# A change to a kernel

A Trainium2 kernel in raw Bass. Each change is traced through the code before it is run; then its result is given, and at the end why.

## The inputs

From the reference program:

~~~python
kernel_name = 'mk_xattn_ffn_d2_seqx_r8_35ece4'
~~~

The reference program's inputs, by name, type and shape:

~~~text
x: float32 [16, 128, 128]
ctx_1024: float32 [16, 120, 128]
L0_xattn_Wq: float32 [128, 128]
L0_xattn_bq: float32 [128]
L0_xattn_Wk: float32 [128, 128]
L0_xattn_bk: float32 [128]
L0_xattn_Wv: float32 [128, 128]
L0_xattn_bv: float32 [128]
L0_xattn_Wo: float32 [128, 128]
L0_xattn_bo: float32 [128]
L0_xattn_w1: float32 [64, 3]
L0_xattn_b1: float32 [64]
L0_xattn_w2: float32 [64, 64]
L0_xattn_b2: float32 [64]
L0_xattn_w3: float32 [1, 64]
L0_xattn_b3: float32 [1]
L0_ffn_norm_scale: float32 [128]
L0_ffn_w_router: float32 [8, 128]
L0_ffn_w_up: float32 [8, 512, 128]
L0_ffn_w_down: float32 [8, 128, 256]
L1_xattn_Wq: float32 [8, 128, 128]
L1_xattn_bq: float32 [8, 128]
L1_xattn_Wk: float32 [8, 128, 128]
L1_xattn_bk: float32 [8, 128]
L1_xattn_Wv: float32 [8, 128, 128]
L1_xattn_bv: float32 [8, 128]
L1_xattn_Wc: float32 [128, 1024]
L1_xattn_bc: float32 [128]
L1_ffn_router_w: float32 [128, 8]
L1_ffn_router_b: float32 [8]
L1_ffn_W1: float32 [8, 128, 64]
L1_ffn_b1: float32 [8, 64]
L1_ffn_W2: float32 [8, 64, 128]
L1_ffn_b2: float32 [8, 128]
~~~

## The kernel

This version passes the check below. Parts that the changes do not touch are left out, as marked.

~~~python
import math
from contextlib import ExitStack
import numpy as np
import concourse.bass as bass
from concourse import mybir
F32 = mybir.dt.float32
F32R = mybir.dt.float32r
BF16 = mybir.dt.bfloat16
U32 = mybir.dt.uint32
ALU = mybir.AluOpType
ACT = mybir.ActivationFunctionType
AX_X = mybir.AxisListType.X
P = 128
NB, LQ, LK, D = 16, 128, 120, 128
H0, DK0 = 16, 8
DH0 = 64
# ... lines 17 to 25 left out
X_GROUPS = 4
# ... lines 27 to 59 left out
def software_pipeline(eng, stages, n=NB, peel=4):
    assert all(lag <= peel - 2 for lag, _ in stages) and (n - peel) % 2 == 0
    def step(b, parity):
        for lag, stage in stages:
            if not isinstance(b, int) or 0 <= b - lag < n:
# ... lines 65 to 79 left out
def reused(eng, sem, b, per=1):
    if not isinstance(b, int) or b >= 2:
        eng.wait_ge(sem, (b - 1) * per)
def build(nc, cols, t, out):
    with ExitStack() as ctx:
# ... lines 85 to 92 left out
        psum = ctx.enter_context(nc.psum_tensor("psum", [P, 8, 512], F32))
# ... lines 94 to 101 left out
        x = sb("x", [P, NB, D])
        ctxT = sb("ctxT", [P, NB, LK])
        qT, (vo_hi, vo_lo) = shared("qT", [P, NB, LQ], [("vo_hi", [P, H1, D], F32R), ("vo_lo", [P, H1, D], F32R)])
# ... lines 105 to 107 left out
        v0 = sb("v0", [LK, NB, D])
# ... lines 109 to 121 left out
        w4T = sb("w4T", [P, 4, D])
        upT = sb("upT", [P, NE * UP_TILES, P])
        dnT = sb("dnT", [P, NE * DN_TILES, D])
        routerT = sb("routerT", [P, NE])
        w1f = sb("w1f", [P, 3, DH0])
        w1T = sb("w1T", [3, DH0])
        w2T = sb("w2T", [DH0, DH0])
        w3c = sb("w3c", [DH0, P])
        qk1 = sb("qk1", [P, H1, D])
        vo1 = sb("vo1", [P, H1, D])
# ... lines 132 to 134 left out
        bout1 = sb("bout1", [1, D])
        router1 = sb("router1", [P, NE])
        ew1 = sb("ew1", [P, NE, F1])
        ew2 = sb("ew2", [P, H1_TILES, D])
        b2rows = sb("b2rows", [P, D])
# ... lines 140 to 143 left out
        bo0 = sb("bo0", [1, D])
        bout0 = sb("bout0", [1, D])
        bc1 = sb("bc1", [1, D])
# ... lines 147 to 149 left out
        nat0 = sb("nat0", [P, 5, D])
        wsm = sb("wsm", [P, 3 + DH0 + DH0])
# ... lines 152 to 156 left out
        mean0 = sb("mean0", [P, NB, 2])
        rstd0 = sb("rstd0", [P, NB])
        xn = sb("xn", [P, 2, D])
        xnT = sb("xnT", [P, 2, LQ])
        work, (gm_hi, gm_lo, gT_hi, gT_lo, _, up_lo) = shared("work", [P, 13552], [
            ("gm_hi", [P, SEQS, LQ], F32R), ("gm_lo", [P, SEQS, LQ], F32R), ("gT_hi", [P, P], F32R),
            ("gT_lo", [P, P], F32R), ("work_head", [P, 9456 - 2 * SEQS * LQ - 2 * P], F32),
            ("up_lo", [P, NE * UP_TILES, P], F32R)])
# ... lines 165 to 167 left out
        upN = area(W_UP, 4096).rearrange("p (t d) -> p t d", d=D)
# ... lines 169 to 172 left out
        wa, (_, up_hi, _, rows_r, _) = shared("wa", [P, 8688], [
            ("wa_head", [P, 3328], F32), ("up_hi", [P, NE * UP_TILES, P], F32R), ("wa_rows", [P, H1_TILES * P], F32),
            ("rows_r", [P, H1_TILES, P], F32R), ("wa_rest", [P, 8688 - 3328 - 4096 - 2 * H1_TILES * P], F32)])
        kexp = wa[:, 0:3840].rearrange("p (z h k) -> p z h k", z=2, h=H0)
        prob = wa[:, 3840:7680].rearrange("p (z h k) -> p z h k", z=2, h=H0)
        craw = wa[0:LK, 7680:7936].rearrange("p (z d) -> p z d", z=2)
        xc = wa[:, 7936:8432].rearrange("p (z c) -> p z c", z=2)
        qs = wa[:, 8432:8688].rearrange("p (z q) -> p z q", z=2)
        mrow = wa[:, 0:H0 * LQ].bitcast(BF16).rearrange("p (z c) -> p z c", z=2)
        vpad = wa[0:LK, 2048:3328].rearrange("p (z g c) -> p z g c", z=2, g=4)
# ... lines 183 to 201 left out
        h1 = wa[:, 0:1024].rearrange("p (z c) -> p z c", z=2)
        b2blk = wa[:, 1024:1536].rearrange("p (s d) -> p s d", s=SEQS)
        yacc = wa[:, 1536:2048].rearrange("p (s d) -> p s d", s=SEQS)
        hg = area(2048, 2048).rearrange("p (m c) -> p m c", m=H1_TILES)
        expert_rows = wa[:, 7424:7936].rearrange("p (m c) -> p m c", m=H1_TILES)
# ... lines 207 to 222 left out
        ld_x = [sem(f"ld_x{g}") for g in range(X_GROUPS)]
        consts_set = sem("consts_set")
        w0_ps, w0_sb = sem("w0_ps"), sem("w0_sb")
        wt_ps, wt_act, wt_dve = sem("wt_ps"), sem("wt_act"), sem("wt_dve")
        f_dve, f_pe, mlp_pe, mlp_act, temp_dve, l1_pe, l1_dve = (
            sem(n) for n in ("f_dve", "f_pe", "mlp_pe", "mlp_act", "temp_dve", "l1_pe", "l1_dve"))
        ln0_st, ln0_ag, ln0_eps, ln0_r = sem("ln0_st"), sem("ln0_ag"), sem("ln0_eps"), sem("ln0_r")
# ... lines 230 to 253 left out
        def _(sp):
            first = [
# ... lines 256 to 264 left out
                (wsm[0:DH0, 0:3], t["L0_xattn_w1"]),
                (wsm[0:DH0, 3:3 + DH0], t["L0_xattn_w2"]),
                (wsm[0:1, 3 + DH0:3 + 2 * DH0], t["L0_xattn_w3"]),
# ... lines 268 to 277 left out
            small_loads = [
                (b1c[0:DH0], t["L0_xattn_b1"].rearrange("(p c) -> p c", c=1)),
                (b2c[0:DH0], t["L0_xattn_b2"].rearrange("(p c) -> p c", c=1)),
# ... lines 281 to 350 left out
        WC_GROUPS = range(12, 14)
        N_GROUPS = 18
        RING_W = 4
        ACT_GROUPS = 9
        def weight_copies(ns, eng, groups):
            for g in groups:
                eng.wait_ge(wt_ps, g + 1)
                src = psum[:, g % RING_W, :].rearrange("p (i d) -> p i d", d=D)
                if g < ACT_GROUPS:
                    ns.copy(weight_groups()[g][0], src).then_inc(wt_act, 1)
                else:
                    ns.tensor_copy(weight_groups()[g][0], src).then_inc(wt_dve, 1)
        def group_copied(eng, g):
            if g < ACT_GROUPS:
                eng.wait_ge(wt_act, g + 1)
            else:
                eng.wait_ge(wt_dve, g - ACT_GROUPS + 1)
# ... lines 368 to 372 left out
        def _(act):
            for g in range(X_GROUPS):
                act.dma_start(x[:, 4 * g:4 * g + 4, :], t["x"][4 * g:4 * g + 4].rearrange("b t d -> t b d")
                              ).then_inc(ld_x[g], 16)
# ... lines 377 to 390 left out
            def a_values(b, z):
                act.wait_ge(a_qkv, b + 1)
                nc.scalar.copy(v0[:, b, :], psum[0:LK, 2, 0:D]).then_inc(a_v, 1)
# ... lines 394 to 407 left out
            weight_copies(nc.scalar, act, range(ACT_GROUPS))
            act.wait_ge(ld_w, 16 * N_W)
            act.wait_ge(mlp_pe, 1)
            nc.scalar.activation(small[0:DH0, 6, :], psum[0:DH0, 4, 0:BH], ACT.Gelu, bias=b1c[0:DH0]
                                 ).then_inc(mlp_act, 1)
            act.wait_ge(mlp_pe, 2)
            nc.scalar.activation(small[0:DH0, 7, :], psum[0:DH0, 5, 0:BH], ACT.Gelu, bias=b2c[0:DH0]
# ... lines 415 to 446 left out
            act.wait_ge(wt_dve, N_GROUPS - ACT_GROUPS)
# ... lines 448 to 451 left out
            def c_slot(g, e):
# ... lines 453 to 456 left out
                if isinstance(g, int) and g == 0:
# ... lines 458 to 488 left out
            def e_slot(g, m):
                v = g * H1_TILES + m
                act.wait_ge(e_h, v + 1)
                if not isinstance(v, int) or v >= 2:
# ... lines 493 to 497 left out
        def _(pool):
# ... lines 499 to 507 left out
            for g in range(X_GROUPS):
                of = slice(4 * g, 4 * g + 4)
                pool.wait_ge(ln0_ag, g + 1)
                nc.gpsimd.tensor_scalar(rstd0[:, of], mean0[:, of, 1], LN_EPS, None, ALU.add).then_inc(ln0_eps, 1)
# ... lines 512 to 523 left out
                nc.gpsimd.tensor_copy(rowneg[:, bass.ds(b * H0, H0)], negmax[:, z, :]).then_inc(a_nkeep, 1)
            def a_expand(b, z):
                pool.wait_ge(a_k, b + 1)
                reused(pool, a_s, b, 2)
                nc.gpsimd.tensor_tensor(kexp[:, z], kT[:, b, :].unsqueeze(1).to_broadcast([P, H0, LK]),
                                        headscale.unsqueeze(2).to_broadcast([P, H0, LK]), ALU.mult
                                        ).then_inc(a_kexp, 1)
            software_pipeline(pool, [(1, a_keep_context), (1, a_expand), (1, a_keep), (3, a_keep_max)], peel=6)
            def tail_rstd(ph):
                s, per = tails[ph], 6 if ph == "b" else 2
                def run(b, z):
                    pool.wait_ge(s["ag"], b + 1)
                    reused(pool, s["xr" if ph == "b" else "xn"], b)
                    r = [rstd[:, z, i:i + 1] for i in range(4)]
                    var = mv[:, z, 1:2]
                    nc.gpsimd.tensor_tensor(r[0], var, eps[:, 1:2], ALU.add).then_inc(s["pool"], 1)
                    pool.wait_ge(s["pool"], b * per + 1)
                    nc.gpsimd.tensor_tensor(r[1], r[0], half_power, ALU.pow).then_inc(s["pool"], 1)
                    if ph == "b":
                        pool.wait_ge(s["pool"], b * per + 2)
                        nc.gpsimd.tensor_tensor(r[2], r[1], r[1], ALU.mult).then_inc(s["pool"], 1)
                        pool.wait_ge(s["pool"], b * per + 3)
                        nc.gpsimd.tensor_tensor(r[0], r[2], var, ALU.mult).then_inc(s["pool"], 1)
                        pool.wait_ge(s["pool"], b * per + 4)
                        nc.gpsimd.tensor_tensor(r[2], r[0], eps[:, 2:3], ALU.add).then_inc(s["pool"], 1)
                        pool.wait_ge(s["pool"], b * per + 5)
                        nc.gpsimd.tensor_tensor(r[3], r[2], half_power, ALU.pow).then_inc(s["pool"], 1)
                return run
            def tail_keep(ph):
                s = tails[ph]
                def run(b, z):
                    pool.wait_ge(s["ev"], b + 1)
                    if ph != "c":
                        nc.gpsimd.tensor_copy(x_hi[:, b, :], xnT[:, z, :]).then_inc(x_rounded[ph], 1)
                        pool.wait_ge(x_rounded[ph], b + 1)
                        nc.gpsimd.tensor_tensor(x_lo[:, b, :], xnT[:, z, :], x_hi[:, b, :].bitcast(F32), ALU.subtract
                                                ).then_inc(s["keep"], 1)
                    else:
                        nc.gpsimd.tensor_copy(xT[:, b, :], xnT[:, z, :]).then_inc(s["keep"], 1)
                return run
            def b_stage(b, z):
                reused(pool, b_s, b, 2)
                nc.gpsimd.tensor_copy(ktS[:, z, :], kT[:, b, :]).then_inc(b_kt, 1)
                reused(pool, b_od, b)
                nc.gpsimd.tensor_copy(
                    vpad[:, z].rearrange("p g (i c) -> p g i c", c=40)[:, :, :, 0:DK0],
                    v0[:, b, :].rearrange("p (g i j) -> p g i j", g=4, j=DK0)).then_inc(b_v, 1)
            pool.wait_ge(a_s, 2 * NB)
            pool.wait_ge(a_bn, 2 * NB)
            pool.wait_ge(a_xc, NB)
            nc.gpsimd.memset(wa[:, 0:H0 * LQ], 0.0).then_inc(mrow_zero, 1)
            nc.gpsimd.memset(vpad[:, :, :, :], 0.0).then_inc(consts_set, 1)
            pool.wait_ge(consts_set, 6)
            pool.wait_ge(l1_pe, 2)
            def b_split(b, z):
                tiles = bass.ds(b * 2, 2)
                pool.wait_ge(b_hi, b + 1)
                nc.gpsimd.tensor_tensor(up_lo[:, tiles, :], upT[:, tiles, :], up_hi[:, tiles, :].bitcast(F32), ALU.subtract
                                        ).then_inc(b_lo, 1)
            software_pipeline(pool, [(0, b_stage), (3, tail_rstd("b")), (2, b_split), (5, tail_keep("b"))], peel=8)
            def c_tails(g):
                for stage, sq in ((tail_rstd, 0), (tail_rstd, 1), (tail_rstd, 2), (tail_keep, 0), (tail_rstd, 3),
                                  (tail_keep, 1), (tail_keep, 2), (tail_keep, 3)):
                    stage("c")(g * SEQS + sq, sq % 2)
            c_tails(0)
            pool.wait_ge(rounded, 3)
            nc.gpsimd.tensor_tensor(vo_lo[:, :, :], vo1[:, :, :], vo_hi[:, :, :].bitcast(F32), ALU.subtract
                                    ).then_inc(halved, 1)
            nc.gpsimd.tensor_tensor(w1_lo[:, :], ew1.rearrange("p n f -> p (n f)"), w1_hi[:, :].bitcast(F32), ALU.subtract
                                    ).then_inc(halved, 1)
            with pool.Fori(1, GROUPS) as g:
                c_tails(g)
            def d_stage(b, z):
                reused(pool, d_vwp, b)
                nc.gpsimd.tensor_copy(c_hi[:, z, :], ctxT[:, b, :]).then_inc(d_chi, 1)
                nc.gpsimd.tensor_copy(cS[:, z, :], ctxT[:, b, :]).then_inc(d_chi, 1)
                pool.wait_ge(d_chi, b * 2 + 2)
                nc.gpsimd.tensor_tensor(c_lo[:, z, :], cS[:, z, :], c_hi[:, z, :].bitcast(F32), ALU.subtract
                                        ).then_inc(d_cs, 1)
            software_pipeline(pool, [(2, d_stage), (4, tail_rstd("d")), (6, tail_keep("d"))], peel=8)
# ... lines 604 to 609 stand in the diff
            nc.vector.tensor_copy(w1T[:, :], psum[0:3, 4, 8:8 + DH0]).then_inc(w0_sb, 1)
# ... lines 611 to 630 stand in the diff
                n = len(carriers)
                carriers.append(sem(f"carried{n}"))
                def stats_wait(b, *waits):
                    for s, v in waits + ((carriers[n], b),):
                        if not isinstance(v, int) or v > 0:
                            dve.wait_ge(s, v)
# ... lines 637 to 642 stand in the diff
                nc.vector.tensor_scalar(xn[:, z, :], x[:, b, :], mean0[:, b, 0:1], rstd0[:, bass.ds(b, 1)],
                                        ALU.subtract, ALU.mult).then_inc(a_xn, 1)
            def a_rowmax(half):
                def run(b, z):
                    dve.wait_ge(a_s, b * 2 + half + 1)
                    if half == 0:
                        reused(dve, a_exp, b, 2)
                        reused(dve, a_nkeep, b)
                    nc.vector.tensor_reduce(
                        negmax[:, z, half * HALF0:(half + 1) * HALF0].rearrange("p (a h) -> p a h", a=2),
                        psum[:, 3 + 2 * half:5 + 2 * half, 0:4 * LK].rearrange("p a (h k) -> p a h k", k=LK),
                        AX_X, ALU.max, negate=True).then_inc(a_neg, 1)
                return run
            def a_stats(half):
                stats_wait = carrier()
                def run(b, z):
                    stats_wait(b, (a_exp, b * 2 + half + 1))
                    for h in range(half * HALF0, (half + 1) * HALF0):
                        s = nc.vector.bn_stats(bnout[:, bass.ds(b * H0 + h, 1), :].rearrange("p a s -> p (a s)"),
                                               prob[:, z, h, :])
                    s.then_inc(a_bn, 1)
                return run
            software_pipeline(dve, [(0, a_norm), (4, a_stats(0)), (3, a_rowmax(0)), (4, a_stats(1)), (3, a_rowmax(1))], peel=6)
            dve.wait_ge(a_nkeep, NB)
            dve.wait_ge(a_k, NB)
            dve.wait_ge(a_bn, 2 * NB)
            mean_e, m2_e, mean_o, m2_o = (bnout[:, :, i] for i in (1, 2, 4, 5))
            HALF_KEYS = LK // 2
            nc.vector.tensor_tensor(small[:, 0, :], mean_e, mean_o, ALU.add)
            nc.vector.tensor_tensor(small[:, 1, :], mean_e, mean_o, ALU.subtract)
            nc.vector.tensor_tensor(small[:, 5, 0:NB], qsum[:, :], ksum[:, :], ALU.mult).then_inc(f_dve, 1)
            dve.wait_ge(f_dve, 1)
            nc.vector.tensor_tensor(small[:, 2, :], small[:, 0, :], small[:, 0, :], ALU.mult)
            nc.vector.tensor_tensor(small[:, 3, :], small[:, 1, :], small[:, 1, :], ALU.mult)
            nc.vector.tensor_tensor(small[:, 4, :].rearrange("p (b h) -> p b h", b=NB),
                                    small[:, 5, 0:NB].unsqueeze(2).to_broadcast([P, NB, H0]),
                                    headmask.unsqueeze(1).to_broadcast([P, NB, H0]), ALU.mult).then_inc(f_dve, 1)
            dve.wait_ge(f_dve, 2)
            nc.vector.scalar_tensor_tensor(out=small[:, 1, :], in0=small[:, 3, :], scalar=HALF_KEYS / 2.0, in1=m2_e,
                                           op0=ALU.mult, op1=ALU.add)
            nc.vector.reciprocal(small[:, 0, :], small[:, 2, :]).then_inc(f_dve, 1)
            dve.wait_ge(f_dve, 3)
            nc.vector.tensor_tensor(small[:, 3, :], small[:, 1, :], m2_o, ALU.add).then_inc(f_dve, 1)
            dve.wait_ge(f_dve, 4)
            nc.vector.scalar_tensor_tensor(out=small[:, 2, :], in0=small[:, 3, :],
                                           scalar=1.0 / ((LK - 1) * HALF_KEYS ** 2), in1=small[:, 0, :],
                                           op0=ALU.mult, op1=ALU.mult).then_inc(f_dve, 1)
            dve.wait_ge(ld_w, 16 * N_W)
            nc.vector.tensor_tensor(bqk[:, :], bqk1[:, 0], bqk1[:, 1], ALU.mult).then_inc(l1_dve, 1)
            weight_copies(nc.vector, dve, range(ACT_GROUPS, N_GROUPS - 3))
            dve.wait_ge(mlp_pe, 3)
            nc.vector.tensor_scalar(small[:, 0, :], psum[:, 4, 256:512], b3c, LOG_T_MIN, ALU.add, ALU.max
                                    ).then_inc(temp_dve, 1)
# ... lines 696 to 702 stand in the diff
            nc.vector.tensor_tensor(small[:, 3, :].rearrange("p (b h) -> p b h", b=NB),
                                    invt.rearrange("p (b h) -> p b h", b=NB),
                                    headmask.unsqueeze(1).to_broadcast([P, NB, H0]), ALU.mult).then_inc(temp_dve, 1)
            dve.wait_ge(temp_dve, 4)
            nc.vector.tensor_reduce(invtT[:, :], small[:, 3, :].rearrange("p (b h) -> p b h", b=NB), AX_X, ALU.add
                                    ).then_inc(temp_dve, 1)
            dve.wait_ge(mlp_pe, 4)
            turned = psum[:, 5, 0:BH].rearrange("p (a q) -> p a q", a=2)
            nc.vector.tensor_copy(mparts[:, :, 0, :], turned).then_inc(temp_dve, 1)
# ... lines 712 to 717 stand in the diff
            nc.vector.tensor_copy(ubias[:, :], psum[:, 6, 2 * H1:3 * H1]).then_inc(l1_dve, 1)
            nc.vector.tensor_copy(bout1[:, :], psum[0:1, 6, 256:256 + D]).then_inc(l1_dve, 1)
            def b_scale(b, z):
                reused(dve, b_qexp, b, 2)
                nc.vector.tensor_scalar(qsc[:, z, :], qT[:, b, :], invtT[:, bass.ds(b, 1)], None, ALU.mult
                                        ).then_inc(b_qsc, 1)
            def b_expand(half):
                def run(b, z):
                    dve.wait_ge(b_qsc, b + 1)
                    reused(dve, b_s, b, 2)
                    heads = slice(half * HALF0, (half + 1) * HALF0)
                    nc.vector.tensor_tensor(qexp[:, z, heads, :],
                                            qsc[:, z, :].unsqueeze(1).to_broadcast([P, HALF0, LQ]),
                                            headmask[:, heads].unsqueeze(2).to_broadcast([P, HALF0, LQ]), ALU.mult
                                            ).then_inc(b_qexp, 1)
                return run
            def b_recip(b, z):
                dve.wait_ge(b_od, b + 1)
                reused(dve, b_oT, b)
                nc.vector.reciprocal(rden[:, z, :], psum[:, 4, LQ:2 * LQ]).then_inc(b_rden, 1)
            def b_norm(b, z):
                dve.wait_ge(b_rden, b + 1)
                reused(dve, b_y, b)
                nc.vector.tensor_tensor(oT[:, z, :], psum[:, 4, 0:LQ], rden[:, z, :], ALU.mult).then_inc(b_oT, 1)
            def b_residual(b, z):
                dve.wait_ge(b_y, b + 1)
                nc.vector.tensor_tensor(x[:, b, :], psum[:, 5, 0:D], x[:, b, :], ALU.add).then_inc(b_x1, 1)
            def tail_stats(ph, ready):
                s, stats_wait = tails[ph], carrier()
                def run(b, z, count=None):
                    stats_wait(b, (ready, b + 1 if count is None else count), (s["ag"], b - 1))
                    nc.vector.bn_stats(bn6[:, z, :], x[:, b, :]).then_inc(s["bn"], 1)
                return run
            def tail_aggr(ph):
                s, stats_wait, pool_per = tails[ph], carrier(), 6 if ph == "b" else 2
                def run(b, z):
                    stats_wait(b, (s["bn"], b + 1), (s["pool"], (b - 1) * pool_per), (s["xn"], b - 1))
                    nc.vector.bn_aggr(mv[:, z, :], bn6[:, z, :]).then_inc(s["ag"], 1)
                return run
            def tail_norm(ph):
                s, pool_per = tails[ph], 6 if ph == "b" else 2
                def run(b, z):
                    dve.wait_ge(s["pool"], (b + 1) * pool_per)
                    reused(dve, s["tp"], b)
                    if ph == "b":
                        reused(dve, s["xr"], b)
                    i = nc.vector.tensor_scalar(xn[:, z, :], x[:, b, :], mv[:, z, 0:1], rstd[:, z, 1:2],
                                                ALU.subtract, ALU.mult)
                    i.then_inc(s["xn"], 1)
                return run
            def tail_rms(b, z):
                s = tails["b"]
                dve.wait_ge(s["xn"], b + 1)
                nc.vector.tensor_scalar(xr[:, z, :], xn[:, z, :], rstd[:, z, 3:4], None, ALU.mult).then_inc(s["xr"], 1)
                nc.vector.tensor_tensor(x[:, b, :], x[:, b, :], xn[:, z, :], ALU.add).then_inc(b_x, 1)
            software_pipeline(dve, [(0, b_scale), (4, tail_norm("b")), (0, b_expand(0)), (4, tail_rms),
                                    (3, b_residual), (0, b_expand(1)), (3, tail_stats("b", b_x1)), (2, b_recip),
                                    (3, tail_aggr("b")), (2, b_norm)], peel=8)
            def route(n, logits, bias):
                at = n * R_COUNT
                count = [at]
                def done(ins):
                    count[0] += 1
                    ins.then_inc(r_dve, 1)
                def after_all():
                    dve.wait_ge(r_dve, count[0])
                if bias is None:
                    done(nc.vector.tensor_copy(lg[:, :, :], logits))
                else:
                    done(nc.vector.tensor_tensor(lg[:, :, :], logits, bias.unsqueeze(1).to_broadcast([P, NB, NE]),
                                                 ALU.add))
                after_all()
                for b in range(NB):
                    i = nc.vector.max(mx8[:, b, :], lg[:, b, :])
                done(i)
                after_all()
                for b in range(NB):
                    i = nc.vector.max_index(ix8[:, b, :], mx8[:, b, :], lg[:, b, :])
                done(i)
                done(nc.vector.tensor_tensor(rt[:, 0, :], mx8[:, :, 1], mx8[:, :, 0], ALU.subtract))
# ... lines 798 to 821 left out
            def c_hidden(g, e):
                u = g * NE + e
                for j in range(DN_TILES):
# ... lines 825 to 827 left out
                    if not isinstance(u, int) or u >= 2:
# ... lines 829 to 831 left out
            def c_accumulate(g, e):
# ... lines 833 to 836 left out
                for sq in range(SEQS):
                    b = g * SEQS + sq
                    i = nc.vector.scalar_tensor_tensor(out=x[:, b, :], in0=psum[:, 4 + e % 2, sq * D:(sq + 1) * D],
# ... lines 840 to 850 left out
            def c_slot(g, e):
                c_hidden(g, e)
                if isinstance(g, int) and g == 0 and e == ROUTE_SLOT:
# ... lines 854 to 856 left out
                elif not isinstance(g, int) or g:
                    c_accumulate(g - 1, NE - 1)
                if not isinstance(g, int) or g:
# ... lines 860 to 900 left out
            def d_residual(b, z):
                dve.wait_ge(d_y, b + 1)
                nc.vector.tensor_tensor(x[:, b, :], psum[:, BANK_TAIL, 128:128 + D], x[:, b, :], ALU.add
# ... lines 904 to 923 left out
            def e_mask(g):
                if not isinstance(g, int) or g:
# ... lines 926 to 931 left out
            def e_residual(g):
                dve.wait_ge(e_y, g + 1)
                if not isinstance(g, int) or g:
# ... lines 935 to 938 left out
            def e_slot(g, m):
                v = g * H1_TILES + m
                if m == 0:
                    e_mask(g)
                    if not isinstance(g, int) or g:
# ... lines 944 to 951 left out
        def _(pe):
            def turn(dst, src, k):
                return nc.tensor.transpose(dst, src, ident[0:k, 0:k])
            pe.wait_ge(ld_first, 16 * N_FIRST)
            for i in range(4):
                m = turn(psum[:, 0, i * D:(i + 1) * D], nat0[:, i, :], P)
            m.then_inc(w0_ps, 1)
            pe.wait_ge(consts_set, 5)
            turn(psum[:, 4, 0:NE], nat0[0:NE, 4, :], NE)
            turn(psum[0:3, 4, 8:8 + DH0], wsm[0:DH0, 0:3], DH0)
            turn(psum[0:DH0, 4, 128:128 + DH0], wsm[0:DH0, 3:3 + DH0], DH0)
            nc.tensor.matmul(psum[0:DH0, 4, 256:256 + P], wsm[0:1, 3 + DH0:3 + 2 * DH0], ones[0:1, :],
                             start=True, stop=True).then_inc(w0_ps, 1)
            pe.wait_ge(w0_sb, 2)
            for c in range(3):
                nc.tensor.matmul(psum[:, 5, c * DH0:(c + 1) * DH0], sel[0:3, c, :], w1T[:, :], start=True, stop=True)
            nc.tensor.matmul(psum[0:1, 5, 256:256 + D], bv0, w4T[:, 3, :], start=True, stop=False)
            nc.tensor.matmul(psum[0:1, 5, 256:256 + D], ones[0:1, 0:1], bo0[:, :], start=False, stop=True
                             ).then_inc(w0_ps, 1)
            def a_turn(b, z):
                pe.wait_ge(a_xn, b + 1)
                pe.wait_ge(ld_ctx[z], (b - z + 2) * 8)
                if not isinstance(b, int) or b >= 1:
                    pe.wait_ge(a_xc, b)
                turn(psum[:, 0, 0:LQ], xn[:, z, :], P)
                turn(psum[:, 0, LQ:LQ + LK], craw[:, z, :], LK).then_inc(a_tps, 1)
            def a_project(b, z):
                pe.wait_ge(a_xc, b + 1)
                if not isinstance(b, int) or b >= 1:
                    pe.wait_ge(a_k, b)
                    pe.wait_ge(a_v, b)
                nc.tensor.matmul(psum[:, 1, 0:LQ], w4T[:, 0, :], xc[:, z, 0:LQ], start=True, stop=True)
                nc.tensor.matmul(psum[:, 1, LQ:LQ + LK], w4T[:, 1, :], xc[:, z, LQ:LQ + LK], start=True, stop=True)
                nc.tensor.matmul(psum[0:LK, 2, 0:D], xc[:, z, LQ:LQ + LK], w4T[:, 2, :], start=True, stop=True
                                 ).then_inc(a_qkv, 1)
            def a_scores(half):
                def run(b, z):
                    pe.wait_ge(a_q, b + 1)
                    pe.wait_ge(a_kexp, b + 1)
                    if not isinstance(b, int) or b >= 1:
                        pe.wait_ge(a_exp, b * 2 + half - 1)
                    for j in range(2):
                        h = half * HALF0 + 4 * j
                        m = nc.tensor.matmul(psum[:, 3 + 2 * half + j, 0:4 * LK], qs[:, z, :],
                                             kexp[:, z, h:h + 4, :].rearrange("p h k -> p (h k)"), start=True, stop=True)
                    m.then_inc(a_s, 1)
                return run
            software_pipeline(pe, [(3, a_scores(0)), (1, a_turn), (3, a_scores(1)), (1, a_project)], peel=6)
            pe.wait_ge(ld_w, 16 * N_W)
            small1 = keep[:, 384:384 + 2 * H1]
            for h in range(H1):
                nc.tensor.matmul(small1[:, h:h + 1], l1N[:, 1, h, :], bqk1[:, 0, h:h + 1], start=True, stop=True)
                m = nc.tensor.matmul(small1[:, H1 + h:H1 + h + 1], l1N[:, 0, h, :], bqk1[:, 1, h:h + 1],
                                     start=True, stop=True)
            m.then_inc(l1_pe, 1)
            pe.wait_ge(a_exp, 2 * NB)
            pe.wait_ge(a_xc, NB)
            pe.wait_ge(a_k, NB)
            pe.wait_ge(a_v, NB)
            def weights(groups):
                for g in groups:
                    if g >= RING_W:
                        group_copied(pe, g - RING_W)
                    if g == WC_GROUPS[-1] + 3:
                        group_copied(pe, WC_GROUPS[-1])
                    for i, ops in enumerate(weight_groups()[g][1]):
                        dst = psum[:, g % RING_W, i * D:(i + 1) * D]
                        m = turn(dst, ops[1], P) if ops[0] == "turn" else \
                            nc.tensor.matmul(dst, ops[1], ops[2], start=True, stop=True)
                    m.then_inc(wt_ps, 1)
            weights(range(ACT_GROUPS))
            pe.wait_ge(f_dve, 5)
            for c, feature in enumerate((small[:, 4, :], rowneg[:, :], small[:, 2, :])):
                m = nc.tensor.matmul(psum[0:DH0, 4, 0:BH], w1f[:, c, :], feature, start=(c == 0), stop=(c == 2))
            m.then_inc(mlp_pe, 1)
            weights(range(ACT_GROUPS, ACT_GROUPS + 3))
            pe.wait_ge(mlp_act, 1)
            nc.tensor.matmul(psum[0:DH0, 5, 0:BH], w2T[:, :], small[0:DH0, 6, :], start=True, stop=True
                             ).then_inc(mlp_pe, 1)
            weights(range(ACT_GROUPS + 3, N_GROUPS - 3))
# ... lines 1032 to 1038 stand in the diff
            for h in range(H1):
                m = nc.tensor.matmul(psum[0:1, 6, 256:256 + D], bqk1[:, 2, h:h + 1], wcT[:, h, :],
                                     start=False, stop=(h == H1 - 1))
            m.then_inc(l1_pe, 1)
            pe.wait_ge(temp_dve, T_SCALED)
# ... lines 1044 to 1049 stand in the diff
                    pe.wait_ge(s["xr" if ph == "b" else "xn"], b + 1)
                    if not isinstance(b, int) or b >= 1:
                        pe.wait_ge(s["ev"], b)
                    if ph == "d":
                        pe.wait_ge(d_x, min(b + 2, NB) if isinstance(b, int) else b + 2)
                    turn(tail_ps, (xr if ph == "b" else xn)[:, z, :], P).then_inc(s["tp"], 1)
                return run
            def tail_logits(ph, dst, weights):
                s = tails[ph]
                def run(b, z):
                    pe.wait_ge(s["ev"], b + 1)
                    nc.tensor.matmul(dst[:, b, :], xnT[:, z, :], weights, start=True, stop=True).then_inc(s["lg"], 1)
                return run
            def b_scores(half):
                def run(b, z):
                    pe.wait_ge(b_qexp, b * 2 + half + 1)
                    pe.wait_ge(b_kt, b + 1)
                    if not isinstance(b, int) or b >= 1:
                        pe.wait_ge(b_exp, b * 2 + half - 1)
                    for j in range(2):
                        h = half * HALF0 + 4 * j
                        nc.tensor.matmul(psum[0:LK, 2 * half + j, :], ktS[:, z, :],
                                         qexp[:, z, h:h + 4, :].rearrange("p h q -> p (h q)"), start=True, stop=False)
                    pe.wait_ge(ld_m[z], (b - z + 2) * 8)
                    for j in range(2):
                        h, dst = half * HALF0 + 4 * j, psum[0:LK, 2 * half + j, :]
                        m = nc.tensor.matmul(dst, onesb[:, :], mrow[:, z, h * LQ:(h + 4) * LQ], start=False, stop=True)
                    m.then_inc(b_s, 1)
                return run
            def b_output(b, z):
                pe.wait_ge(b_exp, b * 2 + 2)
                pe.wait_ge(b_v, b + 1)
                if not isinstance(b, int) or b >= 1:
                    pe.wait_ge(b_oT, b)
                for c, pad in ((0, None), (1, opad)):
                    for g in range(4):
                        for i in range(4):
                            w = vpad[:, z, g, 32 * i:32 * i + 32] if pad is None else pad[:, 32 * i:32 * i + 32]
                            m = nc.tensor.matmul(psum[32 * g:32 * g + 32, 4, c * LQ:(c + 1) * LQ], w,
                                                 probT[:, z, 4 * g + i, :], start=(i == 0), stop=(i == 3))
                m.then_inc(b_od, 1)
            def b_project(b, z):
                pe.wait_ge(b_oT, b + 1)
                if not isinstance(b, int) or b >= 1:
                    pe.wait_ge(b_x1, b)
                nc.tensor.matmul(psum[:, 5, 0:D], oT[:, z, :], w4T[:, 3, :], start=True, stop=False)
                nc.tensor.matmul(psum[:, 5, 0:D], ones[0:1, :], bout0[:, :], start=False, stop=True).then_inc(b_y, 1)
            pe.wait_ge(temp_dve, T_PARTS)
            software_pipeline(pe, [(5, tail_turn("b")), (1, b_scores(0)), (3, b_project), (2, b_output),
                                   (5, tail_logits("b", logits0, routerT)), (1, b_scores(1))], peel=8)
            def c_up_project(g, e):
                columns = lambda a: a[:, bass.ds(g * SEQS, SEQS), :].rearrange("p b q -> p (b q)")
                for j in range(DN_TILES):
                    v = (g * NE + e) * DN_TILES + j
                    if not isinstance(v, int) or v >= DN_TILES:
                        pe.wait_ge(c_h, v - 1)
                    for bank, tile, done in ((2 * j + 1, DN_TILES + j, c_gate), (2 * j, j, c_up)):
                        w = e * UP_TILES + tile
                        nc.tensor.matmul(psum[:, bank, :], up_hi[:, w, :], columns(x_hi), start=True, stop=False)
                        nc.tensor.matmul(psum[:, bank, :], up_hi[:, w, :], columns(x_lo), start=False, stop=False)
                        nc.tensor.matmul(psum[:, bank, :], up_lo[:, w, :], columns(x_hi), start=False, stop=True
                                         ).then_inc(done, 1)
            def c_down_project(g, e):
                u = g * NE + e
                pe.wait_ge(c_h, (u + 1) * DN_TILES)
                if not isinstance(u, int) or u >= 2:
                    pe.wait_ge(c_acc, u - 1)
                for sq in range(SEQS):
                    for j in range(DN_TILES):
                        m = nc.tensor.matmul(psum[:, 4 + e % 2, sq * D:(sq + 1) * D],
                                             hT[:, e % 2, j, sq * LQ:(sq + 1) * LQ], dnT[:, e * DN_TILES + j, :],
                                             start=(j == 0), stop=(j == DN_TILES - 1))
                m.then_inc(c_dn, 1)
            c_turn, c_logits = tail_turn("c"), tail_logits("c", u1, uvec)
            def c_slot(g, e):
                tails_too = not isinstance(g, int) or g > 0
                c_up_project(g, e)
                if e:
                    c_down_project(g, e - 1)
                elif tails_too:
# ... lines 1130 to 1141 left out
            def d_queries(b, z):
                if not isinstance(b, int) or b >= 1:
# ... lines 1144 to 1148 left out
            def d_scores(b, z):
                pe.wait_ge(d_q2, b + 1)
                if not isinstance(b, int) or b >= 1:
# ... lines 1152 to 1156 left out
            def d_values(b, z):
                pe.wait_ge(d_cs, b + 1)
                if not isinstance(b, int) or b >= 1:
# ... lines 1160 to 1173 left out
            def d_output(b, z):
                pe.wait_ge(d_aT, b + 1)
                pe.wait_ge(d_vw, b + 1)
                if not isinstance(b, int) or b >= 1:
                    pe.wait_ge(d_x, b)
                reused(pe, tails["d"]["ev"], b)
                dst = psum[:, BANK_TAIL, 128:128 + D]
# ... lines 1181 to 1190 left out
            def e_hidden(g, m):
                v = g * H1_TILES + m
                if not isinstance(v, int) or v >= 2:
# ... lines 1194 to 1199 left out
            def e_gates(g, m):
                v = g * H1_TILES + m
                pe.wait_ge(e_gm, g + 1)
                if not isinstance(v, int) or v >= 2:
# ... lines 1204 to 1208 left out
            def e_output(g):
                pe.wait_ge(e_b2, g + 1)
                pe.wait_ge(e_hg, (g + 1) * H1_TILES)
                if not isinstance(g, int) or g:
                    pe.wait_ge(e_acc, g)
                for sq in range(SEQS):
                    dst = psum[:, 4, sq * D:(sq + 1) * D]
# ... lines 1216 to 1224 left out
            def e_slot(g, m):
                if not isinstance(g, int) or g or m >= 2:
                    e_hidden(g, m)
                if m == 0 and (not isinstance(g, int) or g):
# ... lines 1229 to 1237 left out
def kernel(**inputs):
# ... lines 1239 to 1249 left out
    out = nc.dram_tensor("out_0_dram", (NB, LQ, D), F32, kind="ExternalOutput").ap()
# ... lines 1251 to 1253 left out
~~~

## The check

Each version is built for the chip and then run in the instruction-level simulator with its race detector on. The run must end, and the outputs must be finite and agree with the reference within bounds. A version can fail by a data race, a semaphore race, a deadlock, NaN or inf, wrong values, a read of memory that it has not written, or a refusal by the build. The simulator fills memory that was never written with NaN and refuses most reads of bytes that still belong to an earlier tile. The race detector takes semaphore waits and drains, with what follows from them, as order. Queue order serves between TensorE's matmuls and transposes, except in the row-tile case below; on another engine it does not order a compute instruction's write after an earlier compute instruction's read, whatever the distance. It also counts as data races, when nothing orders them, two engines on one PSUM bank and 32-partition quadrant, reads included; two matmuls from different row tiles of one tiling mode into one bank and quadrant; and two Pool instructions in which different Q7 cores both read or both write the same 16 partitions, the cores being counted from each operand's start partition. A wait on an engine's compute instruction covers its earlier compute instructions. Most reads of SBUF or PSUM bytes last written under another tensor's name are refused, padding included.

## Change 1, to the kernel above

~~~diff
--- before.py
+++ after.py
@@ -604,6 +604,16 @@
         @block.vector
         def _(dve):
             nc.vector.memset(ones[:, :], 1.0).then_inc(consts_set, 1)
+            bn0 = wa[:, 0:NB * 6].rearrange("p (b s) -> p b s", b=NB)
+            for g in range(X_GROUPS):
+                dve.wait_ge(ld_x[g], 16)
+                for b in range(4 * g, 4 * g + 4):
+                    i = nc.vector.bn_stats(bn0[:, b, :], x[:, b, :])
+                i.then_inc(ln0_st, 1)
+                dve.wait_ge(ln0_st, g + 1)
+                for b in range(4 * g, 4 * g + 4):
+                    i = nc.vector.bn_aggr(mean0[:, b, :], bn0[:, b, :])
+                i.then_inc(ln0_ag, 1)
             dve.wait_ge(w0_ps, 1)
             nc.vector.tensor_copy(w4T[:, :, :], psum[:, 0, :].rearrange("p (i d) -> p i d", i=4)).then_inc(w0_sb, 1)
             dve.wait_ge(w0_ps, 2)
@@ -611,20 +621,6 @@
             nc.vector.tensor_copy(w2T[:, :], psum[0:DH0, 4, 128:128 + DH0]).then_inc(w0_sb, 1)
             nc.vector.tensor_copy(w3c[:, :], psum[0:DH0, 4, 256:256 + P]).then_inc(w0_sb, 1)
             nc.vector.tensor_copy(routerT[:, :], psum[:, 4, 0:NE]).then_inc(w0_sb, 1)
-            bn0 = wa[:, 0:NB * 6].rearrange("p (b s) -> p b s", b=NB)
-            for g in range(X_GROUPS):
-                dve.wait_ge(ld_x[g], 16)
-                for b in range(4 * g, 4 * g + 4):
-                    i = nc.vector.bn_stats(bn0[:, b, :], x[:, b, :])
-                i.then_inc(ln0_st, 1)
-                if g == 1:
-                    dve.wait_ge(w0_ps, 3)
-                    nc.vector.tensor_copy(w1f.rearrange("p c h -> p (c h)"), psum[:, 5, 0:3 * DH0]).then_inc(w0_sb, 1)
-                    nc.vector.tensor_copy(bout0[:, :], psum[0:1, 5, 256:256 + D]).then_inc(w0_sb, 1)
-                dve.wait_ge(ln0_st, g + 1)
-                for b in range(4 * g, 4 * g + 4):
-                    i = nc.vector.bn_aggr(mean0[:, b, :], bn0[:, b, :])
-                i.then_inc(ln0_ag, 1)
             dve.wait_ge(ln0_r, 1)
             carriers = []
             def carrier():
@@ -637,6 +633,10 @@
                     nc.vector.memset(carried[:, n:n + 1], 0.0).then_inc(carriers[n], 1)
                 return stats_wait
             def a_norm(b, z):
+                if isinstance(b, int) and b == 1:
+                    dve.wait_ge(w0_ps, 3)
+                    nc.vector.tensor_copy(w1f.rearrange("p c h -> p (c h)"), psum[:, 5, 0:3 * DH0]).then_inc(w0_sb, 1)
+                    nc.vector.tensor_copy(bout0[:, :], psum[0:1, 5, 256:256 + D]).then_inc(w0_sb, 1)
                 reused(dve, a_tps, b)
                 if isinstance(b, int) and b % 4 == 0 and b < 4 * X_GROUPS:
                     dve.wait_ge(ln0_r, b // 4 + 1 if b == 0 else X_GROUPS)
@@ -696,7 +696,6 @@
             dve.wait_ge(temp_dve, 1)
             nc.vector.tensor_scalar(small[:, 1, :], small[:, 0, :], LOG_T_MAX, math.log(2.0), ALU.min, ALU.add
                                     ).then_inc(temp_dve, 1)
-            weight_copies(nc.vector, dve, range(N_GROUPS - 3, N_GROUPS))
             dve.wait_ge(mlp_act, 3)
             nc.vector.scalar_tensor_tensor(out=small[:, 2, :], in0=rowneg[:, :], scalar=math.sqrt(DK0),
                                            in1=invt[:, :], op0=ALU.mult, op1=ALU.mult).then_inc(temp_dve, 1)
@@ -712,6 +711,7 @@
             dve.wait_ge(temp_dve, 6)
             nc.vector.tensor_tensor(mparts[:, :, 1, :], turned, mparts[:, :, 0, :], ALU.subtract
                                     ).then_inc(temp_dve, 1)
+            weight_copies(nc.vector, dve, range(N_GROUPS - 3, N_GROUPS))
             dve.wait_ge(l1_pe, 2)
             nc.vector.tensor_copy(cvec[:, :], keep[:, 384:384 + H1]).then_inc(l1_dve, 1)
             nc.vector.tensor_copy(uvec[:, :], keep[:, 384 + H1:384 + 2 * H1]).then_inc(l1_dve, 1)
@@ -1032,7 +1032,6 @@
             pe.wait_ge(mlp_act, 2)
             nc.tensor.matmul(psum[:, 4, 256:512], w3c[:, :], small[0:DH0, 7, :], start=True, stop=True
                              ).then_inc(mlp_pe, 1)
-            weights(range(N_GROUPS - 3, N_GROUPS))
             pe.wait_ge(l1_dve, 1)
             nc.tensor.matmul(psum[:, 6, 2 * H1:3 * H1], ones[:, :], bqk[:, :], start=True, stop=True)
             nc.tensor.matmul(psum[0:1, 6, 256:256 + D], ones[0:1, 0:1], bc1[:, :], start=True, stop=False)
@@ -1044,6 +1043,7 @@
             for half in range(2):
                 m = turn(psum[:, 5, half * P:(half + 1) * P], small[:, 2, half * P:(half + 1) * P], P)
             m.then_inc(mlp_pe, 1)
+            weights(range(N_GROUPS - 3, N_GROUPS))
             def tail_turn(ph):
                 s = tails[ph]
                 def run(b, z):
~~~

### Trace

1. Hunks in order.
   - DVE start: the `bn0` loop moves ahead of the `w0_ps` copies. It touches `ld_x`, `ln0_st`, `ln0_ag`, `wa[:, 0:96]` and `mean0`.
   - The old loop is removed, and with it the `g == 1` copies of `w1f` and `bout0` from bank 5.
   - `a_norm`: those two copies and `wait_ge(w0_ps, 3)` now sit at `b == 1`.
   - DVE: `weight_copies` for groups 15, 16, 17 (banks 3, 0, 1) moves from before `mlp_act` 3 to after the `mparts` subtract.
   - PE: `weights(15..17)` moves from before `wait_ge(l1_dve, 1)` to after the two turns that give `mlp_pe` 4.

2. Early statistics. For g = 0, `ld_x[0]` 16 precedes four `bn_stats`, then `ln0_st` 1, then four `bn_aggr` and `ln0_ag` 1; g = 3 ends at 4 and 4. Does the read of `bn0` have its wait? Yes: `dve.wait_ge(ln0_st, g + 1)`, and groups use separate columns. The `x` loads are issued at the start of ACT's block and need nothing from PE in the printed lines, so this loop does not depend on `w0_sb`.

3. `w0_sb` counts. `w4T` gives 1 and `w1T` gives 2, which is what PE's `wait_ge(w0_sb, 2)` needs. `w2T`, `w3c` and `routerT` give 3 to 5; `w1f` and `bout0` give 6 and 7 later. All come from DVE in order. PE's third `w0_ps` depends only on `w0_sb` 2 and precedes PE's pipeline, so the DVE wait at `b == 1` is met.

4. Is `b == 1` a Python int? The stage has lag 0 and peel is 6, with the existing `b % 4 == 0` int test in the same function relying on static early steps. The loop lines themselves are partly left out, but lag ≤ peel − 2 fits a static prologue that covers 1.

5. Bank 5 against `a_scores(1)`, which writes banks 5 and 6. Could PE overwrite bank 5 before DVE copies `w1f`? PE reaches `a_scores(1)` for b = 0 at step 3. At step 2 it ran `a_turn` for b = 1 with `pe.wait_ge(a_xn, b + 1)`, that is 2. The increment to 2 comes from the `xn` instruction after both copies, and a wait on a compute instruction covers earlier compute instructions of that engine. Ordered. `w1f` is read by PE after `f_dve` 5, and `bout0` after `b_oT`; both follow on DVE.

6. Groups 15 to 17 ring. `group_copied(pe, g - RING_W)` waits on groups 11, 12, 13, that is `wt_dve` 3, 4, 5. DVE copies 9 to 14 before reaching the temperature work, so these are met. DVE waits `wt_ps` 16 to 18 after `mlp_pe` 4, and PE issues those groups directly after `mlp_pe` 4. No cycle. The first `b_scores` needs `b_qexp`, which follows the copies on DVE, so banks 0, 1 and 3 are safe.

7. Which waits left with the moved PE block? In the old order `weights(15..17)` stood before the `l1_dve` matmuls, and carried `wt_dve` 3, 4, 5, with `if g == WC_GROUPS[-1] + 3: group_copied(pe, WC_GROUPS[-1])` at g = 16 waiting for group 13. `WC_GROUPS` is 12 and 13, both at least `ACT_GROUPS`, so DVE copies them. The list of destinations is left out, but the name and that special wait point to `wcT`.

8. Who reads `wcT` now? `nc.tensor.matmul(psum[0:1, 6, 256:256 + D], bqk1[:, 2, h:h + 1], wcT[:, h, :], ...)`, which comes before the moved block. PE waits ahead of it:
   - `weights(12..14)` waits for groups 8, 9, 10, so `wt_dve` reaches only 2.
   - `mlp_act` 2 follows `mlp_pe` 2, issued before group 12.
   - `l1_dve` 1 is the `bqk` product, which DVE issues before `weight_copies`.

   None covers `wt_dve` 4 or 5, the copies of groups 12 and 13. The diff shows the whole stretch from `mlp_act` 2 to this loop, so no hidden wait stands between.

9. Can timing hide it? DVE cannot copy group 13 until `wt_ps` 14, while PE goes on with group 14, one 256-column matmul and small ones. Per the Trainium skill's overview, engines run independently and synchronize only through semaphores, so DVE's write of `wcT` and PE's read are unordered whatever the times. An early read might also meet unwritten bytes, but the missing order exists on every schedule.

10. Weighing. The statistics move, the `w1f` move and the ring close. The `wcT` read lost its only cover when the last three groups moved. The forecast is a data race on `wcT` between the DVE copies and PE's `l1_pe` matmuls; reading NaN or unwritten bytes is the lesser alternative.

Verdict before the run: it fails with a data race (chance of passing: 6 in 100).

### Result

The version failed with a data race.

~~~text
RaceCondition: Single-core race (core 0)
WRITE(work) without proper synchronization with prior op READ(work) which is PE instruction #241, but this WRITE is only synchronized with PE instructions through #229.
Prior Instruction I-4896 :  PE Matmult out=[dt.float32@psum_set+3328:[[4096, 1], [1, 128]]] in=[dt.float32@work_set+12288:[[13552, 128], [1, 128]], dt.float32@bqk1_set+16:[[24, 128], [1, 1]]] start_tensor_calc=False stop_tensor_calc=False tile_size=(128, 32) tile_position=(0, 0) 
Current Instruction I-2645 : DVE TensorCopy wait:S[wt_ps]>=13 out=[dt.float32@work_set+12288:[[13552, 128], [1, 512]]] in=[dt.float32@psum_set:[[4096, 128], [1, 512]]]  update:S[wt_dve]++1
~~~

## Trying a fix

Step 8 found this fault. PE instruction #241 is the `l1_pe` matmul reading `wcT` at `work_set+12288`; the unordered WRITE is DVE's group 12 copy (`wt_ps` 13), synchronized only through PE #229. PE needs `wt_dve` 5. Pool's `l1_pe` 2 likewise lost the moved groups, so it waits too.

~~~diff
--- before.py
+++ after.py
@@ -576,4 +576,5 @@
             pool.wait_ge(consts_set, 6)
             pool.wait_ge(l1_pe, 2)
+            pool.wait_ge(wt_dve, N_GROUPS - ACT_GROUPS)
             def b_split(b, z):
                 tiles = bass.ds(b * 2, 2)
@@ -1036,4 +1037,5 @@
             nc.tensor.matmul(psum[:, 6, 2 * H1:3 * H1], ones[:, :], bqk[:, :], start=True, stop=True)
             nc.tensor.matmul(psum[0:1, 6, 256:256 + D], ones[0:1, 0:1], bc1[:, :], start=True, stop=False)
+            group_copied(pe, WC_GROUPS[-1])
             for h in range(H1):
                 m = nc.tensor.matmul(psum[0:1, 6, 256:256 + D], bqk1[:, 2, h:h + 1], wcT[:, h, :],
~~~

PE's wait for `wt_dve` 5 orders the copies of groups 12 and 13 before the `wcT` reads; DVE makes them before it waits for `mlp_pe` 3, so no cycle forms. Pool's wait for `wt_dve` 9 restores the order after groups 15 to 17, and their copies need nothing from Pool's next pipeline. The remaining risk is a left-out wait on ACT or SP that also relied on `l1_pe` 2 covering those groups. A pass is likelier than not. Chance of passing: 77 in 100.

The patched version passed the check.

The run confirms the forecast for the simulator; it was not run on a chip. `group_copied(pe, WC_GROUPS[-1])` cures the reported fault. The added Pool wait for `wt_dve` 9 guesses that left-out source areas relied on `l1_pe` 2; its need is not proven. It gives up any overlap of Pool's b pipeline with the copies of groups 15 to 17. The change's moves stay.

## Why change 1 failed

Before the change, the last three groups' waits stood ahead of the `wcT` loop: group 12 through `g - RING_W` at g = 16, group 13 through the special wait there. The deciding rule is the check's: semaphore waits and drains count as order. A chip could be harmed (not run): the Trainium skill's overview says engines synchronize only through semaphores, so PE may read old bytes and spoil `bout1`.

The trace in hindsight. The forecast before the run was right, and step 8 decided it, with its count of `wt_dve` 2 against the needed 4 and 5. Step 7 inferred that groups 12 and 13 write `wcT` from a left-out list; the message bears this out for group 12, and group 13 remains likely. Step 4 rested on partly left-out pipeline lines. The patched version keeps the moved statistics, the `b == 1` copies and the late groups 15 to 17, and it passes. That settles steps 2 to 5 for the check. For step 6 it does so only with Pool's added wait in place, so it does not show whether the late groups needed that wait.

To carry over. When a block that carries waits is moved later on an engine, list each wait inside it and find every read or write between the old and new places that relied on it, even one unrelated to the block's own work. Check also each signal given between the two places: it no longer covers the block for the engines that wait on it.
